# A change to a kernel

A Trainium2 kernel in raw Bass. Each change is traced through the code before it is run; then its result is given, and at the end why.

## The kernel

This version passes the check below. Parts that the changes do not touch are left out, as marked.

~~~python
from contextlib import ExitStack
import numpy as np
import concourse.bass as bass
from concourse import mybir
F32 = mybir.dt.float32
BF16 = mybir.dt.bfloat16
I32 = mybir.dt.int32
ACT = mybir.ActivationFunctionType
ALU = mybir.AluOpType
AX = mybir.AxisListType
P = 128
NODES, EDGES, D = 3125, 103125, 256
# ... lines 13 to 21 left out
UNROLL = 5
GROUP = UNROLL * P
HALF = GROUP // 2
# ... lines 25 to 28 left out
RUN = 2
SLOT_BATCH, SLOT_UNIT = 16, 8
SLOTS = 864
SLOT_BATCHES = SLOTS // SLOT_BATCH
# ... lines 33 to 70 left out
    def sem(self, name):
        s = self.nc.alloc_semaphore(self._name(name))
        self.sems.append(s)
        return s
class Chain:
    def __init__(self, eng, sem):
        self.eng, self.sem, self.n, self.base = eng, sem, 0, 0
# ... lines 78 to 81 left out
def hot_by(eng, k, out, values, width):
    shape = [P, BATCH, width]
    return eng.tensor_tensor(out, k.lane_iota[:, 0:width].unsqueeze(1).to_broadcast(shape),
                             values.unsqueeze(2).to_broadcast(shape), ALU.is_equal)
def row_tables(k, tables):
# ... lines 87 to 89 left out
    with k.phase() as ph:
# ... lines 91 to 93 left out
        with k.nc.Block() as block:
# ... lines 95 to 101 left out
            def _(act):
                for q, (_, _, c, n) in enumerate(jobs):
                    act.wait_ge(full, q + 1)
                    act.activation(kept[0:n, q, :], turned[q % BANKS][0:n, :], ACT.Copy).then_inc(copied, 1)
# ... lines 106 to 141 left out
def edge_records(k, records):
# ... lines 143 to 145 left out
    with k.phase() as ph:
# ... lines 147 to 153 left out
        with nc.Block() as block:
            @block.sync
            def _(sp):
# ... lines 157 to 165 left out
                for r, c, m in spans:
                    rows = records[1 + c * P:1 + (c + m) * P, :].rearrange("(c e) f -> c (e f)", e=P)
                    sp.dma_start(rows, fields[0:m, r, :, :].rearrange("p e f -> p (e f)")).then_inc(stored, 16)
# ... lines 169 to 192 left out
def align_edges(k):
# ... lines 194 to 201 left out
    with k.phase() as ph:
# ... lines 203 to 226 left out
        with nc.Block() as block:
# ... lines 228 to 239 left out
            def _(dve):
# ... lines 241 to 263 left out
                step(dve.tensor_tensor(passed[:, :, :], number[:, :].unsqueeze(2).to_broadcast(shape),
                                       group_end[:, :].unsqueeze(1).to_broadcast(shape), ALU.is_ge))
                step(dve.tensor_reduce(tile[:, :], passed[:, :, :], AX.X, ALU.add))
                step(dve.tensor_scalar(tile[:, :], tile[:, :], float(T - 1), None, ALU.min))
                step(dve.tensor_tensor(passed[:, :, :], tile[:, :].unsqueeze(2).to_broadcast(shape),
                                       k.lane_iota[:, 0:T].unsqueeze(1).to_broadcast(shape), ALU.is_equal))
                step(dve.tensor_tensor(passed[:, :, :], passed[:, :, :], shift[:, :].unsqueeze(1).to_broadcast(shape),
# ... lines 271 to 284 left out
                step(dve.tensor_tensor(rel[:, :, :], nodes[:, :, 1:GATHERED],
                                       tile[:, :].unsqueeze(2).to_broadcast([P, Q, P]), ALU.subtract))
# ... lines 287 to 302 left out
                B = SLOT_BATCH
# ... lines 304 to 311 left out
                dve.tensor_copy(by_head[:, 0:heads].rearrange("p (n h i) -> p n h i", n=2, h=LINK_HEADS),
                                links[:, 0:2, :].unsqueeze(2).to_broadcast([PB, 2, LINK_HEADS, JOINS]))
# ... lines 314 to 317 left out
            def _(pe):
# ... lines 319 to 321 left out
                for n, rows in enumerate((src, typed)):
                    for q in range(Q):
# ... lines 324 to 326 left out
                        pe.transpose(turned[m % 4][:, 0:P], rows[:, q, :], k.ident[:, :]).then_inc(full, 1)
            @block.sync
            def _(sp):
# ... lines 330 to 341 left out
                for rows, out in zip([rel] + pens, [k.slot_rel] + k.slot_pens):
                    sp.dma_start(out.rearrange("o (p q e) -> (o p) q e", q=Q, p=P), rows[:, :, :]).then_inc(rowed, 16)
# ... lines 344 to 359 left out
JOB = BATCH * P // JOBS
def clear_rows(eng, tables, zeros, cleared):
    per_dma, n = zeros.shape[1] // D, 0
    for table in tables:
        for at in range(0, table.shape[0], P * per_dma):
            rows = min(per_dma, (table.shape[0] - at) // P)
            eng.dma_start(table[at:at + P * rows, :].rearrange("(p r) d -> p (r d)", p=P), zeros[:, 0:rows * D]
# ... lines 367 to 369 left out
class EdgeMLP:
# ... lines 371 to 406 left out
    def hidden(self, pe, b, u, col):
        if col == 0:
            pe.wait_ge(self.attr_in[u], (b - u) * 16 + 32)
        at = slice(col * JOB, (col + 1) * JOB)
        for kk in range(KK):
            for h in range(2):
                pe.wait_ge(self.h_out, b * (2 * JOBS) + (col * 4 + kk * 2 + h + 1))
                pe.matmul(self.h_ps[kk * 2 + h][:, 0:JOB], self.w1[h * 64:(h + 1) * 64, kk * P:(kk + 1) * P],
                          self.attr[h * 64:(h + 1) * 64, u, at], start=True, stop=True).then_inc(self.h_full, 1)
# ... lines 416 to 435 left out
def edge_tables(k, src_lane, dst_lane):
    nc, a = k.nc, k.a
    with k.phase() as ph:
# ... lines 439 to 457 left out
        with nc.Block() as block:
# ... lines 459 to 492 left out
            def _(dve):
# ... lines 494 to 504 left out
                with dve.Fori(0, BATCHES // 2) as i:
                    for u in range(2):
# ... lines 507 to 512 left out
                        for n in range(3):
                            w = weight_parts[:, n, bass.ds(c, BATCH)].unsqueeze(2).to_broadcast([P, BATCH, TILES])
# ... lines 515 to 574 left out
def normalize(k, src, out, eps=1e-5, gamma=None, beta=None):
    nc = k.nc
    with k.phase() as ph:
# ... lines 578 to 586 left out
        with nc.Block() as block:
# ... lines 588 to 593 left out
            def _(dve):
# ... lines 595 to 609 left out
                if gamma is not None:
                    dve.wait_ge(loaded, 32)
                    dve.wait_ge(done, TILES)
                    g = gb[:, 0, :].unsqueeze(1).to_broadcast([P, TILES, D])
                    b = gb[:, 1, :].unsqueeze(1).to_broadcast([P, TILES, D])
# ... lines 615 to 618 left out
            def _(act):
# ... lines 620 to 622 left out
                for t in range(split_at, TILES):
                    act.activation(out[:, t, :], src[:, t, :], ACT.Identity, bias=shift[:, t:t + 1],
                                   scale=std[:, t:t + 1]).then_inc(done, 1)
def node_tiles(k, ph, src, width, load, rhs, evacuate, store=None, stores=0, xT=None, links=0):
# ... lines 627 to 639 left out
    with nc.Block() as block:
# ... lines 641 to 652 left out
        def _(act):
            with act.Fori(0, bodies) as i:
                for u in range(UNROLL):
                    act.activation(ring[:, u, :], src[:, bass.ds(i * UNROLL + u, 1), :], ACT.Copy
                                   ).then_inc(ring_full, 1)
                for u in range(UNROLL):
# ... lines 659 to 663 left out
                    act.activation(ringT[:, u, :, :], turned[u % len(turned)][:, 0:D], ACT.Copy
# ... lines 665 to 710 left out
def aggregate(k, table, index, accT, weights=None, alpha=None, heads=1):
    nc = k.nc
    with k.phase() as ph:
        staged = ph.sb("index_staged", [P, 2, BATCH], I32)
        odd = ph.sb("odd_sums", [P, KK, NWIN])
        rows = ph.sb("rows", [P, 2, BATCH, D])
        hot = ph.sb("hot", [P, 2, BATCH, P])
        messages = ph.sb("messages", [P, 2, BATCH, D]) if alpha else rows
# ... lines 719 to 722 left out
        weighted, multiplied, added, chained = (ph.sem(n) for n in ("weighted", "multiplied", "added", "chained"))
        NPAIR = len(PAIRS)
        with nc.Block() as block:
            @block.scalar
            def _(act):
                with act.Fori(0, BATCHES // 2) as i:
                    for u in range(2):
                        act.wait_ge(rows_in[u], i * (16 * BATCH))
                        act.sem_inc(go, 1)
                        act.activation(staged[:, u, :], index[:, bass.ds(i * (2 * BATCH) + u * BATCH, BATCH)],
                                       ACT.Copy).then_inc(index_staged, 1)
            @block.gpsimd
            def _(pool):
                with pool.Fori(0, BATCHES // 2) as i:
                    for u in range(2):
                        pool.wait_ge(index_staged, i * 2 + (u + 1))
                        if alpha:
                            pool.wait_ge(weighted, i * 2 + (u + 1))
# ... lines 741 to 743 left out
                        for j in range(BATCH):
                            pool.indirect_dma_start(
                                out=rows[:, u, j, :], out_offset=None, in_=table,
# ... lines 747 to 749 left out
            def _(pe):
                pe.sem_inc(multiplied, 2 * NPAIR)
                with pe.Fori(0, BATCHES // 2) as i:
                    for u in range(2):
                        b = i * 2 + u
                        pe.wait_ge(hot_full, b + 1)
                        if alpha:
                            pe.wait_ge(weighted, b + 3)
                        else:
                            pe.wait_ge(rows_in[u], (i + 1) * (16 * BATCH))
                        for p, (j0, n) in enumerate(PAIRS):
                            pe.wait_ge(added, b * BATCH + (j0 + n))
                            for j in range(j0, j0 + n):
                                for kk in range(KK):
                                    ins = pe.matmul(sums[p][:, j - j0, kk, :], messages[:, u, j, kk * P:(kk + 1) * P],
# ... lines 765 to 767 left out
            def _(dve):
                dve.sem_inc(added, BATCH)
                dve.sem_inc(weighted, 2)
# ... lines 771 to 774 left out
                def prepare(i, u):
# ... lines 776 to 785 left out
                    if alpha:
                        dve.wait_ge(rows_in[u], (i + 1) * (16 * BATCH))
                        a = alpha(i, u).rearrange("p h j -> p j h").unsqueeze(3).to_broadcast([P, BATCH, heads, D // heads])
                        dve.tensor_tensor(messages[:, u, :, :].rearrange("p j (h d) -> p j h d", h=heads),
                                          rows[:, u, :, :].rearrange("p j (h d) -> p j h d", h=heads), a, ALU.mult
                                          ).then_inc(weighted, 1)
# ... lines 792 to 818 left out
def scatter_sum(k, table, copies):
    nc = k.nc
    with k.phase() as ph:
# ... lines 822 to 826 left out
        before = ph.sb("before", [P, 2, BATCH])
# ... lines 828 to 844 left out
        with nc.Block() as block:
# ... lines 846 to 861 left out
            def _(act):
                act.sem_inc(o_out, 2)
                act.sem_inc(g_out, NQ)
                with act.Fori(0, BATCHES // 2) as i:
                    for u in range(2):
                        b = i * 2 + u
                        for q, (j0, n) in enumerate(QUADS):
                            act.wait_ge(g_full, b * NQ + (q + 1))
                            act.wait_ge(o_full, (b + 1) * NP2)
                            act.activation(gmat[:, u, j0:j0 + n, :], g_ps[q][:, 0:n, :], ACT.Copy).then_inc(g_out, 1)
                        for m in range(SUM_COPIES):
                            act.wait_ge(scattered[u][m], i * (16 * SCATTERS[m]))
                        for p, (j0, n) in enumerate(PAIRS):
                            act.wait_ge(o_full, b * NP2 + (2 * NP2 + p + 1))
                            act.activation(out[:, u, j0:j0 + n, :], o_ps[p % 4][:, 0:n, :], ACT.Copy).then_inc(o_out, 1)
# ... lines 877 to 955 left out
def layer0_gnn(k):
# ... lines 957 to 972 left out
    with k.phase() as ph:
# ... lines 974 to 978 left out
        with nc.Block() as block:
            @block.sync
            def _(sp):
                sp.dma_start(bias[:, :], a["L0_gnn_b"].to_broadcast([P, D])).then_inc(loaded, 16)
                for g in range(GROUPS):
                    rows = slice(g * GROUP, (g + 1) * GROUP)
                    for m in range(SUM_COPIES):
                        sp.dma_start(parts[:, m, g * UNROLL:(g + 1) * UNROLL, :],
                                     copies[m][rows, :].rearrange("(t p) d -> p t d", p=P)).then_inc(parts_in[g], 16)
            @block.vector
            def _(dve):
# ... lines 990 to 992 left out
                for g in range(GROUPS):
                    dve.wait_ge(parts_in[g], 16 * SUM_COPIES)
                    at = slice(g * UNROLL, (g + 1) * UNROLL)
                    total = parts[:, 0, at, :]
                    for m in range(1, SUM_COPIES):
                        step(dve.tensor_tensor(total, total, parts[:, m, at, :], ALU.add))
                    step(dve.tensor_tensor(total, total, k.dinv[:, at].unsqueeze(2).to_broadcast(shape), ALU.mult))
                    step(dve.tensor_tensor(total, total, bias[:, :].unsqueeze(1).to_broadcast(shape), ALU.add))
                    step(dve.scalar_tensor_tensor(k.x[:, at, :], total, 0.0, k.x[:, at, :], ALU.max, ALU.add))
def from_sums(k, ph, accT, load, update, links):
# ... lines 1003 to 1009 left out
    with nc.Block() as block:
# ... lines 1011 to 1014 left out
        def _(act):
            with act.Fori(0, bodies) as i:
                act.wait_ge(turned_full, i * UNROLL)
                for u in range(UNROLL):
                    act.activation(ring[:, u, :, :], accT[:, :, bass.ds((i * UNROLL + u) * P, P)], ACT.Copy
# ... lines 1020 to 1043 left out
def gate_weights(k, logits, gates, experts, kind, bias=None, chosen=None):
    nc = k.nc
    E = experts
    shape = [P, TILES, E]
    pair = [P, TILES, E, E]
    with k.phase() as ph:
# ... lines 1050 to 1056 left out
        with nc.Block() as block:
# ... lines 1058 to 1072 left out
            def _(dve):
                step = Chain(dve, chained)
                def spread(v):
                    return v[:, :].unsqueeze(2).to_broadcast(shape)
# ... lines 1077 to 1086 left out
                step(dve.tensor_tensor(logits[:, :, :], logits[:, :, :],
                                       br[:, :].unsqueeze(1).to_broadcast(shape), ALU.add))
# ... lines 1089 to 1095 left out
                for t in range(TILES):
                    rivals = values[:, t, :].unsqueeze(1).to_broadcast([P, E, E])
                    own = values[:, t, :].unsqueeze(2).to_broadcast([P, E, E])
# ... lines 1099 to 1102 left out
                step(dve.tensor_tensor(ties[:, :, :, :].rearrange(flat), ties[:, :, :, :].rearrange(flat),
                                       low[:, :, :].rearrange("p e j -> p (e j)").unsqueeze(1).to_broadcast([P, TILES, E * E]),
# ... lines 1105 to 1117 left out
class Experts:
    def __init__(self, count, dims):
        self.count, self.dims = count, dims
        self.at, col = [], 0
        for n_in, n_out in zip(dims, dims[1:]):
            self.at.append(col)
            col += -(-n_in // P) * n_out
        self.columns = col
        self.chunks = [(l, c) for l, n in enumerate(dims[1:-1]) for c in range(-(-n // P))]
    def matrix(self, weights, layer, kk, lo, hi):
        n_in, n_out = self.dims[layer], self.dims[layer + 1]
        c = self.at[layer] + kk * n_out
        return weights[0:min(P, n_in - kk * P), c + lo:c + hi]
def mixture(k, xT, spec, weights, out_bias, act_func, bias, scale=None, gates=None):
    nc = k.nc
    E, chunks = spec.count, spec.chunks
    J = 2 * len(chunks)
# ... lines 1135 to 1137 left out
    with k.phase() as ph:
# ... lines 1139 to 1141 left out
        bias_e = ph.sb("bias_e", [P, 2, len(chunks)])
        scale_e = ph.sb("scale_e", [P, 2, len(chunks)]) if scale is not None else None
# ... lines 1144 to 1160 left out
        with nc.Block() as block:
# ... lines 1162 to 1171 left out
            def _(act):
                act.sem_inc(unit_out, SLOTS - 1)
                def expert(e, s, pair):
                    ins = act.activation(bias_e[:, s, :], bias[:, bass.ds(e, 1), :], ACT.Copy)
                    if scale is not None:
                        ins.then_inc(staged, 1)
                        ins = act.activation(scale_e[:, s, :], scale[:, bass.ds(e, 1), :], ACT.Copy)
                    ins.then_inc(staged, 1)
                    def group(g, n):
                        act.wait_ge(staged, (e + 1) * (1 if scale is None else 2))
                        act.wait_ge(out_full, n * UNROLL + TILES)
                        for j in range(J):
                            l, c = chunks[j // 2]
                            m = min(P, spec.dims[l + 1] - c * P)
                            half = slice((j % 2) * HALF, (j % 2 + 1) * HALF)
                            act.wait_ge(unit_full, n * J + (j + 1))
                            col = (slice(0, m), s, slice(j // 2, j // 2 + 1))
                            act.activation(hidden[l][0:m, c, half], units[j % SLOTS][0:m, 0:HALF], act_func,
                                           bias=bias_e[col], **({"scale": scale_e[col]} if scale is not None else {})
# ... lines 1191 to 1194 left out
            def _(pe):
                pe.sem_inc(out_full, TILES)
                def expert(e, s, pair):
                    pe.wait_ge(w_in[s], pair * 16 + 16)
                    pe.sem_inc(started, 1)
                    def group(g, n):
                        for j in range(J):
                            l, c = chunks[j // 2]
# ... lines 1203 to 1205 left out
                            for kk in range(K):
                                rows = min(P, spec.dims[l] - kk * P)
                                if l == 0:
                                    rhs = xT[:, kk, bass.ds(g * GROUP + (j % 2) * HALF, HALF)]
                                else:
                                    src = chunks.index((l - 1, kk)) * 2 + j % 2
                                    pe.wait_ge(unit_out, n * J + (src + SLOTS))
                                    rhs = hidden[l - 1][0:rows, kk, (j % 2) * HALF:(j % 2 + 1) * HALF]
# ... lines 1214 to 1217 left out
                        L = len(spec.dims) - 2
                        K = -(-spec.dims[L] // P)
                        for u in range(UNROLL):
                            pe.wait_ge(out_out, n * UNROLL + u)
                            for kk in range(K):
                                rows = min(P, spec.dims[L] - kk * P)
                                if u in (0, 2):
                                    src = chunks.index((L - 1, kk)) * 2 + (u == 2)
                                    pe.wait_ge(unit_out, n * J + (src + SLOTS))
                                ins = pe.matmul(outs[u % 3][:, 0:D], hidden[L - 1][0:rows, kk, u * P:(u + 1) * P],
# ... lines 1228 to 1258 left out
class Dispatch:
    def __init__(self, k, ph, experts, hidden, affine):
# ... lines 1261 to 1263 left out
        self.chunks = hidden // P
        self.bias_at = KK * hidden
        self.affine_at = self.bias_at + self.chunks
        self.columns = self.affine_at + (2 * KK if affine else 0)
        k.uid += 1
        self.rows = k.slot_rows[k.routed_layers]
        k.routed_layers += 1
        assert self.rows.shape[0] == self.blocks * BLOCK
# ... lines 1272 to 1275 left out
def assign_slots(k, d, chosen, gates):
    nc = k.nc
    E, NB = d.experts, d.blocks
    with k.phase() as ph:
# ... lines 1280 to 1289 left out
        with nc.Block() as block:
# ... lines 1291 to 1307 left out
            def _(dve):
# ... lines 1309 to 1324 left out
                step(dve.scalar_tensor_tensor(rank[:, :, :], first[:, :].unsqueeze(2).to_broadcast([P, E, TILES]),
# ... lines 1326 to 1333 left out
                for n in range(2):
                    step(dve.tensor_tensor(work[:, :, :], rank[:, :, :],
                                           slot[:, n, :].unsqueeze(1).to_broadcast([P, E, TILES]), ALU.is_equal))
                    step(dve.tensor_tensor(work[:, :, :], work[:, :, :], gates[:, :, :].rearrange("p t e -> p e t"), ALU.mult))
                    step(dve.tensor_reduce(d.gates[:, n, :], work[:, :, :].rearrange(by_tile), AX.X, ALU.add))
                step(dve.tensor_tensor(passed[:, :, :], block_no[:, :].unsqueeze(2).to_broadcast([P, NB, E]),
                                       block_end[:, :].unsqueeze(1).to_broadcast([P, NB, E]), ALU.is_ge))
# ... lines 1341 to 1343 left out
def expert_blocks(k, d, xn, first_part, second_part, out_bias):
    nc = k.nc
    E, C, H, NB = d.experts, d.chunks, d.hidden, d.blocks
    UNITS = 4
    with k.phase() as ph:
        w1, w2 = ph.sb("first_part", [P, 2, d.columns]), ph.sb("second_part", [P, E, C * D])
        b2 = ph.sb("out_bias", [P, E, D])
        rows = ph.sb("rows", [P, 2, 2, D])
# ... lines 1352 to 1372 left out
        with nc.Block() as block:
            @block.sync
            def _(sp):
                reg = sp.alloc_register(ph._name("expert"))
                def load(s, u, turn, more):
                    sp.wait_ge(out_full, s * 2 + 2)
                    sp.dma_start(rows[:, u, :, :], d.rows[bass.ds(s * BLOCK, BLOCK), :].rearrange("(h p) d -> p h d", p=P)
# ... lines 1380 to 1390 left out
            def _(pool):
                for t in range(TILES):
                    for n in range(2):
                        pool.indirect_dma_start(
                            out=d.rows, out_offset=bass.IndirectOffsetOnAxis(ap=d.slots[:, n, t:t + 1], axis=0),
# ... lines 1396 to 1405 left out
            def _(pe):
                reg = pe.alloc_register(ph._name("expert"))
                pe.sem_inc(out_full, 4)
                def turn_rows(s, u, turn):
                    pe.wait_ge(rows_in[u], turn * 16 + 16)
                    for kk in range(KK):
                        for h in range(2):
                            ins = pe.transpose(t_ps[:, kk, h * P:(h + 1) * P], rows[:, u, h, kk * P:(kk + 1) * P],
# ... lines 1414 to 1448 left out
            def _(dve):
# ... lines 1450 to 1452 left out
                def keep_rows(s, u, turn):
# ... lines 1454 to 1458 left out
                    for kk in range(KK):
                        at = d.affine_at + 2 * kk
                        ins = dve.tensor_scalar(xT[:, kk, :], t_ps[:, kk, :], w1[:, u, at:at + 1], w1[:, u, at + 1:at + 2],
# ... lines 1462 to 1509 left out
        def load(sp, sem):
            sp.dma_start(wr[:, :, :], router).then_inc(sem, 16)
            return 16
        def evacuate(dve, t, product, stage, step):
            return dve.tensor_copy(logits[:, bass.ds(t, 1), :], product[:, 0, 0:experts])
        node_tiles(k, ph, xn, experts, load, wr, evacuate, xT=xT)
def load_small(k, pairs):
    with k.phase() as ph:
        loaded = ph.sem("loaded")
        with k.nc.Block() as block:
            @block.sync
            def _(sp):
                for dst, src in pairs:
                    sp.dma_start(dst, src).then_inc(loaded, 16)
                sp.wait_ge(loaded, 16 * len(pairs))
def attention_pass(k, table, qs, heads, sums, bias=None):
    nc = k.nc
    H, B, HD, NB, U = heads, SLOT_BATCH, D // heads, SLOT_BATCHES, SLOT_UNIT
# ... lines 1528 to 1533 stand in the diff
        rows = ph.sb("rows", [P, 4, U, 2 * D])
        rel, spread = ph.sb("rel", [P, 2, E], BF16), ph.sb("spread", [P, 4, U, P], BF16)
        hot = ph.sb("hot", [P, 2, U, P])
        messages = ph.sb("messages", [P, 2, U, H, HD + 1])
        sc, below = ph.sb("sc", [P, B, H]), ph.sb("below_max", [P, B, H])
        same, in_first, in_last = (ph.sb(n, [R, w]) for n, w in (("same", P + 1), ("in_first", P), ("in_last", P)))
        run, top, joined_in = ph.sb("run", [R, P]), ph.sb("top", [R, P]), ph.sb("joined_in", [R, 2])
        link, cont = ph.sb("link", [1, 2, H * JOINS]), ph.sb("cont", [1, 2, B])
        ends, merged = ph.sb("ends", [1, 2, H, JOINS]), ph.sb("merged", [1, 2, H, JOINS])
        joins, newest = ph.sb("joins", [1, 2, B, H]), ph.sb("newest", [1, H])
        kept, share = ph.sb("kept", [1, H]), ph.sb("share", [1, H])
        one, less = ph.sb("one", [1, 1]), ph.sb("less", [1, H])
        q_ps = [ph.ps(f"q{n}", [P, RUN, D]) for n in range(QUERY_BANKS)]
        hot_ps = ph.ps("hot_ps", [P, HALF_U, P])
        sum_ps = [ph.ps(f"sum{n}", [P, 512]) for n in range(2)]
        bank = ph.ps("small", [P, 512])
        s_ps, bias_ps, top_ps = bank[0:R, 0:P], bank[:, P:P + R], bank[:, P:P + R]
        ends_ps, joins_ps, change_ps = bank[0:1, 2 * P:2 * P + 2 * R], bank[0:R, 0:2], bank[:, 2:2 + H]
        index_staged, gathering = ph.sem("index_staged"), ph.sem("gathering")
        rel_in = [ph.sem(f"rel_in{n}") for n in range(2)]
        pens_in, bias_in = ph.sem("pens_in"), [ph.sem(f"bias_in{u}") for u in range(2)]
        rows_in = [[ph.sem(f"rows_in{n}_{h}") for h in range(2)] for n in range(4)]
        go, spread_full, q_full, q_out, hot_full, hot_out = (
            ph.sem(n) for n in ("go", "spread_full", "q_full", "q_out", "hot_full", "hot_out"))
        reduced, bias_full, scored, s_full, scanned, ends_full, ends_out = (
            ph.sem(n) for n in ("reduced", "bias_full", "scored", "s_full", "scanned", "ends_full", "ends_out"))
        joined, joins_full, joins_out, topped, top_full = (
            ph.sem(n) for n in ("joined", "joins_full", "joins_out", "topped", "top_full"))
        share_in, share_out, change_full, lowered, exp_out = (
# ... lines 1563 to 1568 stand in the diff
        LAST = NB // TURN - 1
        def batches(eng, body):
            for u in range(TURN):
                body((0, u), u == 0, NB)
            with eng.Fori(1, LAST) as i:
                for u in range(TURN):
                    body((i, u), False, NB)
            for u in range(TURN):
                body((LAST, u), False, TURN - 1 - u)
        def number(t):
            return t[0] * TURN + t[1]
        def later(t, n):
            return t[0] + (t[1] + n) // TURN, (t[1] + n) % TURN
        def both_turns(t, each):
            return t[0] * each + each
        with nc.Block() as block:
            @block.sync
            def _(sp):
                start = sp.alloc_register(ph._name("first_edge"))
# ... lines 1588 to 1592 left out
                def load(t, first, left):
                    b, u = number(t), t[1]
                    load_rel(t, 0)
                    if bias is not None:
                        sp.wait_ge(bias_full, b + 1)
                        sp.sem_inc(loading, 1)
                        for j in range(B):
                            sp.reg_load(start, k.slot_start[0:1, bass.ds(b * B + j, 1)])
                            at = nc.snap(start, min_val=0, max_val=EDGES)
                            sp.dma_start(bias_rows[j * H:(j + 1) * H, u, :], bias[:, bass.ds(at, P)]).then_inc(bias_in[u], 16)
                    load_rel(t, 1)
                    sp.wait_ge(topped, b + 1)
                    sp.sem_inc(loading, 1)
                    for pen, pens in zip((same, in_first, in_last), k.slot_pens):
                        per_head = pens[:, bass.ds(b * (2 * E), 2 * E)].rearrange("o (j e) -> (o j) e", j=B)
                        sp.dma_start(pen[0:R, 0:P], per_head.unsqueeze(1).to_broadcast([B, H, P])).then_inc(pens_in, 16)
                    by_head = k.batch_links[bass.ds(b, 1), 0:2 * LINK_HEADS * JOINS].rearrange("o (n m) -> o n m", n=2)
                    sp.dma_start(link[0:1, :, :], by_head[:, :, 0:H * JOINS]).then_inc(pens_in, 16)
                    sp.dma_start(cont[0:1, :, :].rearrange("o n i -> o (n i)"),
                                 k.batch_links[bass.ds(b, 1), 2 * LINK_HEADS * JOINS:LINKS]).then_inc(pens_in, 16)
                batches(sp, load)
            @block.gpsimd
            def _(pool):
                def gather(t, first, left):
                    b, u = number(t), t[1]
                    pool.wait_ge(index_staged, b + 1)
# ... lines 1619 to 1624 stand in the diff
                                    out=rows[:, u * 2 + n, j, :], out_offset=None, in_=table,
                                    in_offset=bass.IndirectOffsetOnAxis(ap=staged[:, u, n * U + j:n * U + j + 1], axis=0)
                                ).then_inc(rows_in[u * 2 + n][h], 16)
                batches(pool, gather)
            @block.scalar
            def _(act):
                def stage(t):
                    act.activation(staged[:, t[1], :], index[:, bass.ds(number(t) * B, B)], ACT.Copy
                                   ).then_inc(index_staged, 1)
                def keep_hot(t, n, h):
                    b = number(t)
                    act.wait_ge(hot_full, b * 4 + (n * 2 + h + 9))
                    if h == 0:
                        act.wait_ge(summed, b * GROUPS + (n + 1) * (GROUPS // 2))
                    act.activation(hot[:, n, h * HALF_U:(h + 1) * HALF_U, :], hot_ps[:, :, :], ACT.Copy
                                   ).then_inc(hot_out, 1)
                def keep_ends(t):
                    act.wait_ge(ends_full, number(t) + 1)
                    lasts, firsts = (ends_ps[:, n * R:(n + 1) * R].rearrange("o (j h) -> o h j", h=H) for n in range(2))
                    act.activation(ends[0:1, 0, :, 1:], lasts, ACT.Copy).then_inc(ends_out, 1)
                    act.activation(ends[0:1, 1, :, 1:], firsts[:, :, ::-1], ACT.Copy).then_inc(ends_out, 1)
                def exponentials(t, n):
                    act.wait_ge(summed, number(t) * GROUPS + (n + 1) * (GROUPS // 2))
                    act.activation(messages[:, n, :, :, HD], below[:, n * U:(n + 1) * U, :], ACT.Exp).then_inc(exp_out, 1)
                def batch(t, first, left):
                    b, u = number(t), t[1]
                    keep_ends(t)
                    keep_hot(t, 0, 0)
                    keep_hot(t, 0, 1)
                    act.wait_ge(joined, b + 1)
                    act.activation(ends[0:1, 0, :, 0], merged[0:1, 0, :, B], ACT.Copy).then_inc(ends_out, 1)
                    act.wait_ge(joins_full, b + 1)
                    act.activation(joined_in[:, :], joins_ps, ACT.Copy).then_inc(joins_out, 1)
                    act.wait_ge(share_in, b + 1)
                    act.activation(share[0:1, :], kept[0:1, :], ACT.Exp).then_inc(share_out, 1)
                    act.wait_ge(lowered, b + 1)
                    exponentials(t, 0)
# ... lines 1662 to 1667 stand in the diff
                                act.wait_ge(rows_in[u * 2 + n][h], both_turns(t, 16 * HALF_U))
                        act.sem_inc(go, 1)
                        stage(later(t, 2))
                act.wait_ge(cleared, 5)
                for u in range(2):
                    stage((0, u))
                batches(act, batch)
            @block.tensor
            def _(pe):
                tiles = [pe.alloc_register(ph._name(f"query_tile{n}")) for n in range(2)]
                pe.sem_inc(summed, GROUPS)
                pe.sem_inc(hot_full, 8)
                pe.sem_inc(bias_full, 2)
                pe.wait_ge(cleared, 5)
                def queries(t, g):
                    b, n = number(t), g // (GROUPS // 2)
                    reg = tiles[g % 2]
                    pe.reg_load(reg, k.slot_tile[0:1, bass.ds(b * GROUPS + g, 1)])
                    tile = nc.snap(reg, min_val=0, max_val=TILES - 1)
                    if g % (GROUPS // 2) == 0:
                        pe.wait_ge(spread_full, b * 2 + (n + 3))
                    pe.wait_ge(q_out, b * GROUPS + (g + 1))
                    for r in range(RUN):
                        for m in range(3):
                            ins = pe.matmul(q_ps[g % QUERY_BANKS][:, r, :], spread[:, t[1] * 2 + n, g * RUN % U + r, :],
                                            qs[:, bass.ds(tile, 1), m, :], start=m == 0, stop=m == 2)
                    ins.then_inc(q_full, 1)
                def turn_hot(t, n, h):
                    pe.wait_ge(hot_out, number(t) * 4 + (n * 2 + h + 1))
                    for j in range(HALF_U):
                        ins = pe.matmul(hot_ps[:, j, :], spread[:, t[1] * 2 + n, h * HALF_U + j, :], k.ident_b[:, :],
                                        start=True, stop=True)
                    ins.then_inc(hot_full, 1)
                def add_up(t, g):
                    b, n = number(t), g // (GROUPS // 2)
                    if g * RUN % HALF_U == 0:
# ... lines 1704 to 1709 stand in the diff
                        ins = pe.matmul(sum_ps[g % 2][:, 0:W], hot[:, n, j, :],
                                        messages[:, n, j, :, :].rearrange("p h d -> p (h d)"),
                                        start=r == 0, stop=r == RUN - 1)
                    ins.then_inc(summed, 1)
                def turn_bias(t):
                    b, u = number(t), t[1]
                    pe.wait_ge(rescaled, b)
                    pe.wait_ge(bias_in[u], both_turns(t, 16 * B))
                    pe.sem_inc(turning, 1)
                    pe.transpose(bias_ps, bias_rows[:, u, :], k.ident[0:R, 0:R]).then_inc(bias_full, 1)
                def turn_scores(t):
                    pe.wait_ge(scored, number(t) + 1)
                    pe.sem_inc(turning, 1)
                    pe.transpose(s_ps, sc[:, :, :].rearrange("p j h -> p (j h)"), k.ident[:, :]).then_inc(s_full, 1)
                def turn_ends(t):
                    pe.wait_ge(scanned, number(t) + 1)
                    pe.sem_inc(turning, 1)
                    pe.transpose(ends_ps[:, 0:R], run[:, P - 1:P], k.ident[0:R, 0:R])
                    pe.transpose(ends_ps[:, R:2 * R], top[:, 0:1], k.ident[0:R, 0:R]).then_inc(ends_full, 1)
# ... lines 1729 to 1787 left out
                for g in range(4):
                    queries((0, 0), g)
                if bias is not None:
                    turn_bias((0, 0))
                for g in range(4, GROUPS):
                    queries((0, 0), g)
                for g in range(4):
                    queries((0, 1), g)
                turn_scores((0, 0))
                batches(pe, batch)
                for g in range(4, GROUPS):
                    add_up((LAST, TURN - 1), g)
            @block.vector
            def _(dve):
                tiles = [dve.alloc_register(ph._name(f"sum_tile{g}")) for g in range(GROUPS)]
                step, link_step = Chain(dve, chained), Chain(dve, linked)
                links = 4
                dve.sem_inc(spread_full, 2)
                dve.sem_inc(topped, 1)
# ... lines 1807 to 1812 stand in the diff
                dve.memset(less[0:1, :], -1.0).then_inc(cleared, 1)
                dve.memset(same[:, P:P + 1], -BIG).then_inc(cleared, 1)
                dve.memset(ends[0:1, :, :, :], -BIG).then_inc(cleared, 1)
                dve.wait_ge(cleared, 5)
                dve.sem_inc(ends_out, 1)
                def spread_out(t, n):
                    dve.wait_ge(rel_in[n], number(t) * 16 + 16)
                    dve.wait_ge(hot_full, number(t) * 4 + (n * 2 + 2))
                    dve.tensor_scalar(spread[:, t[1] * 2 + n, :, :].rearrange("p j e -> p (j e)"), rel[:, n, :],
                                      k.lane_col[:, 0:1], None, ALU.is_equal).then_inc(spread_full, 1)
                def multiply(t, g):
                    unit, half = t[1] * 2 + g * RUN // U, g * RUN % U // HALF_U
                    if g * RUN % HALF_U == 0:
                        dve.wait_ge(rows_in[unit][half], both_turns(t, 16 * HALF_U))
                    dve.wait_ge(q_full, number(t) * GROUPS + (g + 1))
                    keys = rows[:, unit, g * RUN % U:g * RUN % U + RUN, 0:D]
                    dve.tensor_tensor(keys, q_ps[g % QUERY_BANKS][:, :, :], keys, ALU.mult).then_inc(q_out, 1)
                def reduce(t):
                    b = number(t)
                    dve.wait_ge(q_out, b * GROUPS + (GROUPS + QUERY_BANKS))
                    products = rows[:, t[1] * 2:t[1] * 2 + 2, :, 0:D].rearrange("p n j (h d) -> p (n j) h d", h=H)
# ... lines 1834 to 1860 left out
                def join_chunks(t):
# ... lines 1862 to 1868 left out
                    for n in range(2):
                        into = joins[0:1, n, ::1 - 2 * n, :]
                        ins = dve.tensor_tensor(into, merged[0:1, n, :, 0:B].rearrange("o h i -> o i h"),
                                                cont[0:1, n, :].unsqueeze(2).to_broadcast([1, B, H]), ALU.add)
                    link_step(ins)
                    dve.sem_inc(joined, 1)
                    link_step(dve.tensor_tensor(newest[0:1, :], joins[0:1, 0, 0, :], merged[0:1, 1, :, B], ALU.max))
                    dve.tensor_tensor(kept[0:1, :], joins[0:1, 0, 0, :], newest[0:1, :], ALU.subtract).then_inc(share_in, 1)
                def raise_tops(t):
                    dve.wait_ge(joins_out, number(t) + 1)
                    link_step(dve.scalar_tensor_tensor(top[:, :], in_first[:, :], joined_in[:, 0:1], top[:, :], ALU.add, ALU.max))
                    assert link_step.n == links
                    dve.scalar_tensor_tensor(top[:, :], in_last[:, :], joined_in[:, 1:2], top[:, :], ALU.add, ALU.max
                                             ).then_inc(topped, 1)
                def lower(t):
                    dve.wait_ge(top_full, number(t) + 1)
                    dve.tensor_tensor(below[:, :, :], sc[:, :, :], top_ps.rearrange("p (j h) -> p j h", h=H),
                                      ALU.subtract).then_inc(lowered, 1)
                def rescale(t):
                    b = number(t)
                    tile = nc.snap(tiles[0], min_val=0, max_val=TILES - 1)
                    mine = sums[:, bass.ds(tile, 1), :, :].rearrange("p a h d -> p (a h) d")
                    dve.wait_ge(added, b * GROUPS + 2)
                    dve.wait_ge(change_full, b + 1)
# ... lines 1893 to 1904 stand in the diff
                    if left:
                        multiply(after, 0)
                    if not first:
                        add(before, 2)
                    if left:
                        spread_out(after, 1)
                        multiply(after, 1)
                    if not first:
                        add(before, 3)
                    join_chunks(t)
                    if not first:
                        add(before, 4)
                    if left:
                        multiply(after, 2)
                    if not first:
                        add(before, 5)
                    raise_tops(t)
                    if left:
                        multiply(after, 3)
# ... lines 1924 to 1966 left out
def normalized_sums(k, sums, heads, out):
    HD = D // heads
    with k.phase() as ph:
        share, chained = ph.sb("share", [P, TILES, heads]), ph.sem("chained")
        with k.nc.Block() as block:
            @block.vector
            def _(dve):
                step = Chain(dve, chained)
                step(dve.tensor_scalar(share[:, :, :], sums[:, :, :, HD], 0.5, None, ALU.max))
                step(dve.reciprocal(share[:, :, :], share[:, :, :]))
                for t in range(TILES):
                    ins = dve.tensor_tensor(out[:, t, :].rearrange("p (h d) -> p h d", h=heads), sums[:, t, :, 0:HD],
                                            share[:, t, :].unsqueeze(2).to_broadcast([P, heads, HD]), ALU.mult)
# ... lines 1980 to 1982 left out
def segment_softmax(k, scores, heads, alphas, scale=1.0, bias=None, more_loops=False):
    nc = k.nc
    H, N = heads, CHUNKS
    with k.phase() as ph:
# ... lines 1987 to 2003 left out
        exp_in, exp_out, stored = ph.sem("exp_in"), ph.sem("exp_out"), ph.sem("stored")
        rows = "h (p i) -> p h i"
# ... lines 2006 to 2008 left out
        with nc.Block() as block:
            @block.sync
            def _(sp):
                sp.dma_start(dst_i[:, :], k.a["dst_rows"]).then_inc(loaded, 16)
                sp.dma_start(sc[:, :, :], scores.rearrange(rows, p=P)).then_inc(loaded, 16)
                if bias is not None:
                    sp.dma_start(seg[:, :, :], bias.rearrange(rows, p=P)).then_inc(loaded, 16)
                if more_loops:
                    sp.dma_start(src_i[:, :], k.a["src_row"].rearrange("o (p i) -> (o p) i", p=P)).then_inc(loaded, 16)
                sp.wait_ge(exp_out, 2)
                sp.dma_start(alphas.rearrange(rows, p=P), sc[:, :, :]).then_inc(stored, 16)
                sp.wait_ge(stored, 16)
            @block.scalar
            def _(act):
                act.wait_ge(exp_in, 1)
                act.activation(sc[:, :, :], sc[:, :, :], ACT.Exp).then_inc(exp_out, 1)
# ... lines 2025 to 2036 left out
            def _(dve):
# ... lines 2038 to 2044 left out
                for n, at in enumerate((0, N - 1)):
                    step(dve.tensor_scalar(ends[n][:, :], dst[:, :], dst[:, at:at + 1], None, ALU.is_equal))
                    step(dve.tensor_scalar(end_pens[n][:, :], ends[n][:, :], 1.0, BIG, ALU.subtract, ALU.mult))
                    step(dve.tensor_copy(edge_vals[:, 2 + n, :], dst[:, at:at + 1].to_broadcast([P, H])))
                if scale != 1.0:
                    step(dve.tensor_scalar(sc[:, :, :], sc[:, :, :], scale, None, ALU.mult))
# ... lines 2051 to 2101 left out
                dve.wait_ge(exp_out, 1)
# ... lines 2103 to 2106 left out
                dve.tensor_tensor(sc[:, :, :], sc[:, :, :], seg[:, :, :], ALU.mult).then_inc(exp_out, 1)
def load_alphas(k, alphas, heads, ci, out):
# ... lines 2109 to 2111 left out
    with k.phase() as ph:
# ... lines 2113 to 2115 left out
        with nc.Block() as block:
# ... lines 2117 to 2131 left out
            def _(act):
                for q, (g0, n) in enumerate(quads):
                    act.wait_ge(full, q + 1)
                    act.activation(out[:, g0:g0 + n, :], ps[q % 2][:, 0:n, 0:R], ACT.Copy).then_inc(emptied, 1)
def typed_tables(k, xn, kinds, qs, table):
    nc, a = k.nc, k.a
    HD = D // L1_HEADS
# ... lines 2139 to 2141 left out
    with k.phase() as ph:
# ... lines 2143 to 2165 left out
        def job(j):
            return j // J, j % 2, j // 2 % 2, slice(j // 4 % 2 * R4, (j // 4 % 2 + 1) * R4)
        with nc.Block() as block:
            @block.sync
            def _(sp):
# ... lines 2171 to 2173 left out
                for n, name in enumerate(("L1_gnn_att", "L1_gnn_msg")):
                    for h in range(2):
                        at = slice(h * HD, (h + 1) * HD)
                        for o in range(KK):
                            sp.dma_start(blocks[at, n, o, :, at], a[name][at, o, :, :]).then_inc(blocked, 16)
# ... lines 2179 to 2195 left out
            def _(act):
                def fetch(t):
                    act.activation(ring[:, :, :], xn[:, bass.ds(t * 2, 2), :], ACT.Copy).then_inc(ring_full, 1)
                def empty(t):
                    for m in range(M):
                        h, kk = m // KK, m % KK
                        act.wait_ge(m_full, t * M + (m + 1))
                        act.activation(masked[:, kk, :, h * P:(h + 1) * P], m_ps[kk][:, :, :], ACT.Copy).then_inc(m_out, 1)
                def pair(t, more):
# ... lines 2205 to 2209 left out
                    act.activation(kvT[:, :, :, :], kv_ps[:, :, :, :], ACT.Copy).then_inc(kv_out, 1)
# ... lines 2211 to 2213 left out
                    for j in range(0, 2 * J, 2):
# ... lines 2215 to 2218 left out
                        act.activation(stage[:, h, rels, 0, o * P:(o + 1) * P], r_ps[j % 3][:, :, :], ACT.Copy
# ... lines 2220 to 2225 left out
            def _(dve):
# ... lines 2227 to 2229 left out
                p4 = pri[:, :, :].unsqueeze(3).to_broadcast([P, KK, RELS, P])
                for o in range(KK):
                    dve.scalar_tensor_tensor(blocks[:, 0, o, :, :], blocks[:, 0, o, :, :], 1.0 / HD ** 0.5,
                                             p4[:, o, :, :], ALU.mult, ALU.mult).then_inc(blocked, 1)
                def mask(t):
                    shape = [P, 2 * TYPES, P]
                    types = kinds[:, bass.ds(t * 2, 2), :].rearrange("p h y -> p (h y)").unsqueeze(2)
                    dve.tensor_tensor(diag[:, :, :, :].rearrange("p h y l -> p (h y) l"),
                                      k.ident[:, :].unsqueeze(1).to_broadcast(shape), types.to_broadcast(shape), ALU.mult
# ... lines 2239 to 2299 left out
def layer1_gnn(k):
    nc, a = k.nc, k.a
    H, HD = L1_HEADS, D // L1_HEADS
    table = nc.dram_tensor("l1_kv", [RELS * (TILES + 1) * P, 2 * D], F32, kind="Internal").ap()
    with k.phase() as ph:
        kinds = ph.sb("kinds", [P, TILES + 1, TYPES])
        gains = ph.sb("gains", [P, TILES, TYPES])
        with k.phase() as inner:
# ... lines 2308 to 2310 left out
            with nc.Block() as block:
# ... lines 2312 to 2320 left out
                def _(dve):
# ... lines 2322 to 2329 left out
                    step(dve.tensor_tensor(gains[:, :, :], kinds[:, 0:TILES, :],
                                           skip[:, :].unsqueeze(1).to_broadcast([P, TILES, TYPES]), ALU.mult))
# ... lines 2332 to 2336 left out
        sums = ph.sb("sums", [P, TILES, H, HD + 1])
# ... lines 2338 to 2354 left out
def layer2_gnn(k):
    nc, a = k.nc, k.a
    H = 8
    HD = D // H
    table = nc.dram_tensor("l2_kv", [NPAD, 2 * D], F32, kind="Internal").ap()
    with k.phase() as ph:
        sums = ph.sb("sums", [P, TILES, H, HD + 1])
        with k.phase() as outer:
            qs = outer.sb("queries", [P, TILES, 3, D], BF16)
            k.slot_start = outer.sb("slot_start", [1, SLOTS], I32)
            with k.phase() as middle:
# ... lines 2366 to 2373 left out
                def evacuate(dve, t, product, stage, step):
                    scale = float(1.0 / np.sqrt(HD))
# ... lines 2376 to 2378 left out
                    step(dve.tensor_scalar(part[0], query, scale, None, ALU.mult))
                    step(dve.scalar_tensor_tensor(rest[:, :], query, scale, part[0], ALU.mult, ALU.subtract))
# ... lines 2381 to 2464 left out
def gat_scores(k, nodes, scores):
    nc = k.nc
    with k.phase() as ph:
# ... lines 2468 to 2479 left out
        with nc.Block() as block:
# ... lines 2481 to 2513 left out
            def _(act):
                for g in range(BATCH):
                    act.wait_ge(full, g + 1)
                    act.activation(kept[:, g, :], ps[g % 2][0:62, 0:P], ACT.Copy).then_inc(emptied, 1)
# ... lines 2518 to 2559 left out
def layer0_ffn(k):
    a = k.a
    with k.phase() as ph:
# ... lines 2563 to 2568 left out
        bs, be = ph.sb("shared_bias", [P, 1, len(SHARED0.chunks)]), ph.sb("expert_bias", [P, 4, len(EXPERTS0.chunks)])
# ... lines 2570 to 2592 left out
def layer3_ffn(k):
    nc, a = k.nc, k.a
    E, C = 8, len(EXPERTS3.chunks)
    with k.phase() as ph:
# ... lines 2597 to 2602 left out
        b, g, be, m, v = (ph.sb(n, [P, E, C]) for n in ("b", "g", "be", "m", "v"))
# ... lines 2604 to 2621 left out
        mixture(k, xT, EXPERTS3, a["L3_ffn_W"], a["L3_ffn_bo"], ACT.Relu, b, scale=g, gates=gates)
# ... lines 2623 to 2641 left out
def lay_out(i):
    o = {}
    def padded(a, rows, fill=0):
        a = np.asarray(a)
        return np.concatenate([a, np.full((rows - a.shape[0],) + a.shape[1:], fill, a.dtype)])
# ... lines 2647 to 2662 left out
    def packed(*matrices):
        cols = []
        for w in matrices:
            w = np.asarray(w)
            w = w.reshape((-1,) + w.shape[-2:])
            rows = -(-w.shape[1] // P) * P
            w = np.concatenate([w, np.zeros((w.shape[0], rows - w.shape[1], w.shape[2]), w.dtype)], axis=1)
# ... lines 2670 to 2740 left out
~~~

## The check

Each version is built for the chip and then run in the instruction-level simulator with its race detector on. The run must end, and the outputs must be finite and agree with the reference within bounds. A version can fail by a data race, a semaphore race, a deadlock, NaN or inf, wrong values, a read of memory that it has not written, or a refusal by the build. The simulator fills memory that was never written with NaN and refuses most reads of bytes that still belong to an earlier tile.

## Change 1, to the kernel above

~~~diff
--- before.py
+++ after.py
@@ -1528,6 +1528,8 @@
     W, R, E = H * (HD + 1), B * H, U * P
     GROUPS, HALF_U = B // RUN, U // 2
     TURN, QUERY_BANKS = 2, 4
+    PIECES = 16
+    OWN = HALF_U - PIECES // H
     index = k.slot_index
     with k.phase() as ph:
         staged = ph.sb("index_staged", [P, 2, B], I32)
@@ -1563,6 +1565,7 @@
             ph.sem(n) for n in ("share_in", "share_out", "change_full", "lowered", "exp_out"))
         weighted, summed, added, rescaled, chained, linked = (
             ph.sem(n) for n in ("weighted", "summed", "added", "rescaled", "chained", "linked"))
+        pieced = ph.sem("pieced")
         cleared, turning, loading = ph.sem("cleared"), ph.sem("turning"), ph.sem("loading")
         if bias is not None:
             bias_rows = ph.sb("bias_rows", [R, 2, P])
@@ -1619,6 +1622,8 @@
                     for n in range(2):
                         for h in range(2):
                             pool.wait_ge(weighted, b * 4 + (n * 2 + h + 1))
+                            if n == h == 1:
+                                pool.wait_ge(pieced, b * PIECES + PIECES)
                             pool.sem_inc(gathering, 1)
                             for j in range(h * HALF_U, (h + 1) * HALF_U):
                                 pool.indirect_dma_start(
@@ -1662,6 +1667,11 @@
                     exponentials(t, 1)
                     keep_hot(t, 1, 0)
                     keep_hot(t, 1, 1)
+                    act.wait_ge(exp_out, b * 2 + 2)
+                    for j in range(HALF_U + OWN, U):
+                        for h in range(H):
+                            act.activation(messages[:, 1, j, h, 0:HD], rows[:, u * 2 + 1, j, D + h * HD:D + (h + 1) * HD],
+                                           ACT.Copy, scale=messages[:, 1, j, h, HD:HD + 1]).then_inc(pieced, 1)
                     if left > 1:
                         for n in range(2):
                             for h in range(2):
@@ -1704,6 +1714,8 @@
                         half = g * RUN // HALF_U
                         pe.wait_ge(hot_out, b * 4 + (half + 2))
                         pe.wait_ge(weighted, b * 4 + (half + 9))
+                        if half == 3:
+                            pe.wait_ge(pieced, b * PIECES + 3 * PIECES)
                     pe.wait_ge(added, b * GROUPS + (g + 1))
                     for r in range(RUN):
                         j = g * RUN % U + r
@@ -1807,6 +1819,7 @@
                 dve.sem_inc(q_out, QUERY_BANKS)
                 dve.sem_inc(hot_out, 1)
                 dve.sem_inc(weighted, 8)
+                dve.sem_inc(pieced, 2 * PIECES)
                 dve.sem_inc(added, 2)
                 dve.memset(sums[:, :, :, :], 0.0).then_inc(cleared, 1)
                 dve.memset(one[0:1, :], 1.0).then_inc(cleared, 1)
@@ -1893,12 +1906,16 @@
                     dve.scalar_tensor_tensor(mine, change_ps.unsqueeze(2).to_broadcast([P, H, HD + 1]), 1.0, mine,
                                              ALU.add, ALU.mult).then_inc(rescaled, 1)
                 def weigh(t, n, h):
-                    at = slice(h * HALF_U, (h + 1) * HALF_U)
+                    chunks = OWN if n == h == 1 else HALF_U
+                    if not chunks:
+                        dve.sem_inc(weighted, 1)
+                        return
+                    at = slice(h * HALF_U, h * HALF_U + chunks)
                     if h == 0:
                         dve.wait_ge(exp_out, number(t) * 2 + (n + 1))
                     dve.tensor_tensor(messages[:, n, at, :, 0:HD],
                                       rows[:, t[1] * 2 + n, at, D:2 * D].rearrange("p j (h d) -> p j h d", h=H),
-                                      messages[:, n, at, :, HD].unsqueeze(3).to_broadcast([P, HALF_U, H, HD]), ALU.mult
+                                      messages[:, n, at, :, HD].unsqueeze(3).to_broadcast([P, chunks, H, HD]), ALU.mult
                                       ).then_inc(weighted, 1)
                 def batch(t, first, left):
                     before, after, second = later(t, -1), later(t, 1), later(t, 2)
~~~

### Trace

1. The hunks, in order.
   - Constants: `PIECES = 16`, `OWN = HALF_U - PIECES // H`.
   - One new semaphore, `pieced`.
   - Pool: an extra `wait_ge(pieced, b * PIECES + PIECES)` before the gathers of `n == h == 1`.
   - ACT: a wait on `exp_out`, then scaled copies from `rows` values into `messages[:, 1, j, h, 0:HD]`, each incrementing `pieced`.
   - PE: at `half == 3`, a wait for `pieced` at `b * PIECES + 3 * PIECES`.
   - DVE prologue: `sem_inc(pieced, 2 * PIECES)`.
   - DVE `weigh`: the last quarter shrinks to `OWN` chunks; with `OWN` zero the instruction becomes a bare `dve.sem_inc(weighted, 1)`.

2. Constants. `SLOT_UNIT` is 8, so U = 8 and HALF_U = 4; B = 16, GROUPS = 8, NB = 54, LAST = 26. `layer2_gnn` has H = 8, HD = 32, so OWN = 4 - 2 = 2. For layer 1, `blocks[at, n, o, :, at]` places two heads of width HD on the 128 partitions for each of KK = 2 halves of D. That fits HD = 64, so H = 4 and OWN = 4 - 4 = 0. `layer1_gnn` allocates `sums` as `[P, TILES, H, HD + 1]`, the form `attention_pass` takes; its call is left out. The branch `if not chunks` exists for exactly this case. OWN is never negative.

3. Number of pieces. `range(HALF_U + OWN, U)` is j = 6, 7 with 8 heads, or j = 4..7 with 4 heads: 16 increments either way, equal to PIECES.

4. Do the `pieced` thresholds match? The prologue gives 32; batch b ends at 32 + 16(b + 1) = 16b + 48. PE asks for 48 at b = 0, 480 at b = 27, 896 at b = 53: exactly its own batch. Pool asks for 16 and 32 at b = 0 and 1, met by the prologue, and 48 at b = 2, which is batch 0, the last user of that `rows` unit. The prologue increment precedes the memsets whose `cleared` count ACT awaits with `act.wait_ge(cleared, 5)`, so ACT increments come after it. This count closes.

5. Is the scale written before ACT reads it? `exponentials(t, 1)` writes column HD and makes the second increment of `exp_out` in the batch. `act.wait_ge(exp_out, b * 2 + 2)` waits for completion, so the same-engine read is safe. The scale is a `[P, 1]` fp32 SBUF operand; the Trainium skill's ScalarE page allows scale as a per-partition pointer. Input and output are `[P, HD]`, and the last input ends at D + H·HD = 2D, the end of the row.

6. Are the gathered values present? The ACT pieces have no direct `rows_in` wait. However, `multiply` waits on `rows_in[unit][half]` for every half before making its products. Scores come from these products, and ACT passes `act.wait_ge(lowered, b + 1)`, incremented by `lower` on `sc`. The gathered row carries keys and values together, so the order reaches D:2D as well.

7. Could PE still be reading the old `messages`? `exponentials(t, 1)` waits for `summed` at 8b + 8. With the initial 8, that is every sum of batch b - 1, and the pieces follow it on ACT. DVE writes j = 4, 5 with H = 8 while ACT writes 6, 7; no bytes are shared. PE waits for both `weighted` and `pieced` before half 3. With H = 8 the slices and the broadcast `[P, chunks, H, HD]` agree at chunks = 2.

8. Is there a cycle? The pieces wait only on ACT's own exponentials. PE's half 3 of batch t needs pieces that ACT issues after `keep_hot(t, 1, 1)`. The next batch's `keep_hot` of n = 1 needs sums of batch t, whose pieces are earlier in ACT's program. Pool's gather for t + 2 needs batch t's pieces, and staging for t + 2 already follows them. No new cycle appears.

9. Now the zero branch with H = 4. Batch 0 raises `weighted` from 8: `weigh(0,0)` to 9, `weigh(0,1)` to 10, `weigh(1,0)` to 11 on completion, then `dve.sem_inc(weighted, 1)`. PE's half 2 waits for b*4 + 11 = 11; Pool for batch 2, n = 1, h = 0 waits for 8 + 3 = 11. Which increment can supply that 11?
   The first three are attached to engine instructions and fire at completion. The last is attached to no DVE instruction. The Trainium skill's PSUM page says that sequencer-only semaphore operations wait only for earlier instructions to be dispatched, not completed, and that such an increment is not a completion signal.
   So `sem_inc` can make the count 11 while the `tensor_tensor` of `weigh(1,0)` is still running. The wait at 11 then has two possible suppliers.

10. Does something in the branch restore the order? The branch is `dve.sem_inc(weighted, 1)` followed by `return`. The only wait in `weigh` is on `exp_out` under `h == 0`, so it is not issued for (1, 1). The call sites are in the omitted tail of `batch`. A `multiply` between the calls would wait on `q_full` and `rows_in`, neither of which carries the completion of `weigh(1,0)`. A chain wait there would close it, but none is printed. Contrast `link_step(ins)` before `dve.sem_inc(joined, 1)`, where a chain step precedes the loose increment.

11. Consequence if unordered: PE at half 2 has `hot_out`, `weighted` and `added` as guards, and only half 3 has `pieced`. Pool could overwrite the values that `weigh(1,0)` is reading. This follows from the ambiguous semaphore wait. The prologue's loose `sem_inc(weighted, 8)` precedes all weighted operations and raises no such question.

12. Weighing. The copies, shapes, `pieced` counts and engine cycles close. The H = 8 use is sound on the printed lines. The fault that remains is the loose `weighted` increment in the H = 4 use, which runs first, in layer 1. It is expected to appear as a semaphore race, ahead of the data race it permits. The omitted call sites leave room for a wait that would save it, so the forecast is held with moderate confidence.

Verdict before the run: it fails with a semaphore race (chance of passing: 42 in 100).

### Result

The version failed with a semaphore race.

~~~text
SemaphoreRace: Pool (I-6175) waits for semaphore $138 weighted_452 >= 11, which can be met by DVE (I-8895) (incremented it to 11) and also by DVE (I-8908) (incremented it to 12): on hardware the wait may pass after either.
~~~

## Trying a fix

Step 9 found this fault. Pool's wait for `weighted` at 11 meets DVE's increment to 11, from `weigh(1,0)`, and the bare `dve.sem_inc(weighted, 1)` to 12. The repair can order that loose increment after the completion of `weigh(1,0)`; only the zero branch needs it.

~~~diff
--- before.py
+++ after.py
@@ -1909,4 +1909,5 @@
                     chunks = OWN if n == h == 1 else HALF_U
                     if not chunks:
+                        dve.wait_ge(weighted, number(t) * 4 + 11)
                         dve.sem_inc(weighted, 1)
                         return
~~~

Before batch b's loose increment the count is 8 + 4b + 3, so the new wait at 4b + 11 is met exactly by that batch's third product. The increment to 4b + 12 is then ordered after those that Pool and PE count at 4b + 11. DVE waits only on its own earlier work, so no cycle arises. The remaining risk is a second fault in the ACT pieces that the race hid; the printed counts argue against one. Chance of passing: 85 in 100.

The patched version passed the check.

The pass confirms that waiting for `number(t) * 4 + 11` before the loose increment cures the fault in the simulator; the patched version was not run on a chip. The forecast's "met exactly by that batch's third product" rests on left-out call sites. The run bears it out in that the wait blocks nothing for ever. The piece copies stay.

## Why change 1 failed

The rule that decides the case: an increment that a wait does not count is safe when it is ordered after the wait, or after the increments that the wait counted. The loose one was ordered after neither. The rule is the checker's; the Trainium skill's PSUM page gives the reason that program order alone does not place the loose increment after the multiply's completion. Before the change, quarter (1,1) had its own multiply with an attached increment.

By that page a chip could be harmed: Pool's gather may overwrite `rows` still being read (not run).

The trace in hindsight. The forecast was right, and steps 9 and 10 decided it. Step 10 rested on the left-out call sites in `batch`; the result settles that nothing there ordered the two increments for the checker. Step 2 inferred four heads for layer 1 from `typed_tables`, since that call is left out, and step 12 inferred that layer 1 meets the fault. The early overwrite of step 11 was not seen in a run; the patched version does not allow it through this increment, because DVE waits for the multiply's completion before it.

To carry over. When a change lets a compute instruction shrink to nothing and puts a bare semaphore increment in its place, check whether an earlier completion increment on the same semaphore may still be pending, since the bare one can meet a wait meant for it.
